# A change to a kernel

A Trainium2 kernel in Tile for eight cores. Each change is traced through the code before it is run; then its result is given, and at the end why.

## The inputs

From the reference program:

~~~python
kernel_name = 'mk_prb_d1_jaxref_r4_b4c94a'
~~~

The reference program's inputs, by name, type and shape, before any split over the cores:

~~~text
L0_attn_x: bfloat16 [4, 2048, 256]
L0_attn_Wq: bfloat16 [256, 256]
L0_attn_bq: bfloat16 [256]
L0_attn_Wk: bfloat16 [256, 256]
L0_attn_bk: bfloat16 [256]
L0_attn_Wv: bfloat16 [256, 256]
L0_attn_bv: bfloat16 [256]
L0_attn_Wp: bfloat16 [256, 256]
L0_attn_bp: bfloat16 [256]
L0_attn_bias_table: bfloat16 [499, 16]
L0_attn_temperature: bfloat16 [1]
L0_ffn_w1: bfloat16 [1024, 256]
L0_ffn_b1: bfloat16 [1024]
L0_ffn_w2: bfloat16 [256, 1024]
L0_ffn_b2: bfloat16 [256]
~~~

## The kernel

This version passes the check below.

~~~python
import numpy as np
import ml_dtypes
import concourse.bass as bass
import concourse.tile as tile
from concourse import mybir
from contextlib import ExitStack
FP = mybir.dt.float32
BF = mybir.dt.bfloat16
ALU = mybir.AluOpType
ACTF = mybir.ActivationFunctionType
AX = mybir.AxisListType
ET = mybir.EngineType
NTOK = 2048
EMB = 256
NH = 16
NHG = 4
NT = 16
WLEN = 768
SLOTS = 3
HEAD_KT = 4
QK_BOUND = 40.0
GUARD_ENGINES = [ET.PE, ET.Activation, ET.DVE]
BIAS_BOUND = 20.0
QB = [(0, 512), (512, 256), (768, 128), (896, 128)]
KORD = [0, 1, 2, 3, 4, 5, 8, 9, 10, 11, 12, 13, 6, 7, 14, 15]
BIAS = {(6, 0): 1, (7, 0): 0, (7, 1): 1, (14, 0): 3, (15, 0): 2, (15, 1): 3}
def input_shard_spec():
    return {"L0_attn_x": (("core_a", "core_b"), None, None)}
def kernel(tc, ins, outs):
    nc = tc.nc
    out = outs[0]
    pid = nc.partition_id()
    half = pid % 2
    ident_np = np.eye(128, dtype=np.float32).astype(ml_dtypes.bfloat16)
    ident_d = nc.inline_tensor(ident_np, name="ident_c")
    flip_d = nc.inline_tensor(np.ascontiguousarray(ident_np[::-1]), name="flip_c")
    scr = nc.dram_tensor("bias_scr", [NH, WLEN], BF)
    scr2 = nc.dram_tensor("bias_scr2", [NH, 512], BF)
    with ExitStack() as st:
        con = st.enter_context(tc.sbuf_pool(name="con", bufs=1))
        wk = st.enter_context(tc.sbuf_pool(name="wk", bufs=2))
        pp = st.enter_context(tc.sbuf_pool(name="pp", bufs=5))
        sqp = st.enter_context(tc.sbuf_pool(name="sqp", bufs=3))
        w1p = st.enter_context(tc.sbuf_pool(name="w1p", bufs=1))
        dr = st.enter_context(tc.tile_pool(name="dr", bufs=1, space=bass.MemoryType.DRAM))
        ps_s = st.enter_context(tc.psum_pool(name="ps_s", bufs=2))
        ps_a = st.enter_context(tc.psum_pool(name="ps_a", bufs=1))
        ps_m = st.enter_context(tc.psum_pool(name="ps_m", bufs=1))
        st.enter_context(tc.manual_schedule(engines={ET.Activation, ET.PE, ET.DVE, ET.Pool}))
        nc.scalar.preload_act_table_set("natural_log_exp_and_others")
        xo = con.tile([128, NT, EMB], BF, name="xo")
        xv = ins["L0_attn_x"][0].rearrange("(i two p) c -> two p i c", two=2, p=128)
        own = xv[bass.ds(half, 1)].rearrange("o p i c -> (o p) i c")
        oth = xv[bass.ds(1 - half, 1)].rearrange("o p i c -> (o p) i c")
        nc.sync.dma_start(out=xo[:, 0:2], in_=own[:, 0:2])
        nc.sync.dma_start(out=xo[:, 2:4], in_=own[:, 2:4])
        wraw = {}
        def load_w(nm, eng):
            t = con.tile([128, 2, EMB], BF, name="raw" + nm)
            eng.dma_start(out=t[:], in_=ins["L0_attn_" + nm].rearrange("(k p) c -> p k c", p=128))
            wraw[nm] = t
        load_w("Wk", nc.scalar)
        load_w("Wq", nc.scalar)
        ident = con.tile([128, 128], BF, name="ident")
        nc.scalar.dma_start(out=ident[:], in_=ident_d[:, :])
        brow = con.tile([1, 3, NH, 32], BF, name="brow")
        nc.gpsimd.memset(brow[:], 0.0)
        nc.gpsimd.memset(brow[:, 1, :, 16:17], 1.0)
        tmp1 = con.tile([128, 1], BF, name="tmp1")
        with nc.allow_non_contiguous_dma(reason="padded bias rows"):
            nc.scalar.dma_start(out=tmp1[:], in_=ins["L0_attn_temperature"][:].partition_broadcast(128))
            for k, nm in enumerate(("bq", "bk", "bv")):
                nc.sync.dma_start(out=brow[:, k, :, 0:16], in_=ins["L0_attn_" + nm].rearrange("(o h d) -> o h d", o=1, d=16))
            nc.sync.dma_start(out=xo[:, 4:8], in_=own[:, 4:8])
            load_w("Wv", nc.sync)
        nc.sync.dma_start(out=xo[:, 8:12], in_=oth[:, 0:4])
        tab = con.tile([128, 4, NH], BF, name="tab")
        tv = ins["L0_attn_bias_table"]
        nc.sync.dma_start(out=xo[:, 12:16], in_=oth[:, 4:8])
        flip = con.tile([128, 128], BF, name="flip")
        wpad = {}
        for nm in ("Wk", "Wq"):
            t = con.tile([128, 2, NH, 32], BF, name="pad" + nm)
            nc.gpsimd.memset(t[:], 0.0)
            wpad[nm] = t
        epsb = con.tile([128, 1], FP, name="epsb")
        nc.vector.memset(epsb[:], 1e-5)
        one1 = con.tile([1, 1], BF, name="one1")
        nc.vector.memset(one1[:], 1.0)
        ones = con.tile([128, 128], BF, name="ones")
        nc.vector.memset(ones[:], 1.0 / 1024.0)
        wz = pp.tile([128, 512], BF, name="P")
        nc.vector.memset(wz[:], 0.0)
        vt = con.tile([128, NT, NH, 32], BF, name="vt")
        nc.gpsimd.memset(vt[:, 0:4, :, 16:32], 1.0)
        nc.gpsimd.memset(vt[:, 4:16, :, 16:32], 1.0)
        wp_pad = con.tile([128, NHG, EMB], BF, name="wp_pad")
        w1n = con.tile([128, 8, EMB], BF, name="w1n")
        w2n = con.tile([128, 2, 1024], BF, name="w2n")
        bpb = con.tile([128, EMB], BF, name="bpb")
        b2b = con.tile([128, EMB], BF, name="b2b")
        b1b = con.tile([128, 8], BF, name="b1b")
        sc = con.tile([128, 1], FP, name="sc")
        bqk = con.tile([128, 3, NHG], FP, name="bqk")
        bqs = con.tile([128, NHG], FP, name="bqs")
        bv_b = con.tile([128, NHG], BF, name="bv_b")
        whl = con.tile([NH, WLEN], BF, name="whl")
        nc.gpsimd.memset(wp_pad[:], 0.0)
        nc.gpsimd.memset(tab[:], 0.0)
        nc.gpsimd.memset(whl[:], 0.0)
        def later_loads():
            nc.sync.dma_start(out=tab[:, 0:3, :], in_=tv[0:384, :].rearrange("(k p) h -> p k h", p=128))
            nc.sync.dma_start(out=tab[0:115, 3, :], in_=tv[384:499, :])
            nc.sync.dma_start(out=flip[:], in_=flip_d[:, :])
            nc.sync.dma_start(out=blk[:], in_=blk_d[:, :])
            nc.sync.dma_start(out=w1n[:], in_=ins["L0_ffn_w1"].rearrange("(t p) c -> p t c", p=128))
            nc.sync.dma_start(out=w2n[:], in_=ins["L0_ffn_w2"].rearrange("(t p) c -> p t c", p=128))
            wpv = ins["L0_attn_Wp"].rearrange("(g j d) c -> j d g c", j=4, d=16)
            for j in range(4):
                nc.sync.dma_start(out=wp_pad[32 * j:32 * j + 16, :, :], in_=wpv[j])
            nc.sync.dma_start(out=bpb[:], in_=ins["L0_attn_bp"][:].partition_broadcast(128))
            nc.sync.dma_start(out=b2b[:], in_=ins["L0_ffn_b2"][:].partition_broadcast(128))
            with nc.allow_non_contiguous_dma(reason="tiny"):
                nc.sync.dma_start(out=b1b[:], in_=ins["L0_ffn_b1"].rearrange("(t p) -> p t", p=128))
        mv = con.tile([128, NT, 2], FP, name="mv")
        rstd = con.tile([128, NT], FP, name="rstd")
        xnT = con.tile([128, 2, NTOK], BF, name="xnT")
        kT = con.tile([128, NHG, NTOK], BF, name="kT")
        qT = con.tile([128, NHG, 1024], BF, name="qT")
        xns = {}
        def stats(i0, n):
            bs = [wk.tile([128, 6], FP, name="bs%d" % k) for k in range(n)]
            for k in range(n):
                nc.vector.bn_stats(bs[k][:], xo[:, i0 + k, :])
                if k:
                    nc.vector.bn_aggr(mv[:, i0 + k - 1, :], bs[k - 1][:])
            nc.vector.bn_aggr(mv[:, i0 + n - 1, :], bs[n - 1][:])
        def ln_rstd(i0, n):
            s = slice(i0, i0 + n)
            nc.scalar.activation(rstd[:, s], mv[:, s, 1], ACTF.Ln, bias=epsb[:])
            nc.scalar.activation(rstd[:, s], rstd[:, s], ACTF.Exp, scale=-0.5)
        def ln_apply(c, zs, eng):
            if c not in xns:
                xns[c] = wk.tile([128, 4, EMB], BF, name="xn")
            for z in zs:
                i = 4 * c + z
                eng.tensor_scalar(xns[c][:, z, :], xo[:, i, :], mv[:, i, 0:1], rstd[:, i:i + 1], op0=ALU.subtract, op1=ALU.mult)
        def transp(c, h):
            pt = ps_m.tile([128, 2, 256], BF, name="M")
            for z in range(2):
                for k in range(2):
                    nc.tensor.transpose(pt[:, k, 128 * z:128 * z + 128], xns[c][:, 2 * h + z, 128 * k:128 * k + 128], ident[:])
            a = 512 * c + 256 * h
            nc.vector.tensor_copy(xnT[:, :, a:a + 256], pt[:])
        def proj_mm(p, nm, g, cs):
            for k in range(2):
                nc.tensor.matmul(p, wpad[nm][:, k, 4 * g:4 * g + 4, :].rearrange("p h d -> p (h d)"), xnT[:, k, cs], start=(k == 0), stop=(k == 1))
        def proj_k(g, a, w):
            p = ps_m.tile([128, w], FP, name="M")
            proj_mm(p[:], "Wk", g, slice(a, a + w))
            nc.vector.tensor_scalar_add(kT[:, g, a:a + w], p[:], bqk[:, 1, g:g + 1])
        def proj_q(g, a, w):
            p = ps_m.tile([128, w], FP, name="M")
            proj_mm(p[:], "Wq", g, slice(a, a + w))
            nc.vector.tensor_scalar(qT[:, g, a:a + w], p[:], bqk[:, 0, g:g + 1], sc[:], op0=ALU.add, op1=ALU.mult)
        def proj_v(i, n=1):
            p = ps_m.tile([128, n, EMB], FP, name="M")
            for z in range(n):
                for k in range(2):
                    nc.tensor.matmul(p[:, z, :], xnT[:, k, 128 * (i + z):128 * (i + z) + 128], wraw["Wv"][:, k, :], start=(k == 0), stop=(k == 1))
            nc.vector.tensor_copy(vt[:, i:i + n, :, 0:16], p[:].rearrange("p z (h d) -> p z h d", d=16))
        biasT = con.tile([128, 4, NH, 128], BF, name="biasT")
        t498 = con.tile([NH, 1], FP, name="t498")
        def bias_prep():
            pb = ps_m.tile([NH, 512], BF, name="M")
            for k in range(4):
                nc.tensor.transpose(pb[:, 128 * k:128 * k + 128], tab[:, k, :], ident[:])
            nc.vector.tensor_copy(t498[:], pb[:, 498:499])
            nc.vector.tensor_scalar(whl[:, 0:499], pb[:, 0:499], t498[:], sc[0:NH, :], op0=ALU.subtract, op1=ALU.mult)
            nc.sync.dma_start(out=scr[:, :], in_=whl[:])
            nc.sync.dma_start(out=scr2[:, :], in_=whl[:, bass.ds(half * 256, 512)])
            sa, sb = scr[:, :], scr2[:, :]
            for blk in range(4):
                if blk < 2:
                    src = bass.AP(sa.tensor, 128 * (1 + 2 * blk), [[1, 128], [WLEN, NH], [1, 128]])
                else:
                    src = bass.AP(sb.tensor, 256 * (blk - 2), [[1, 128], [512, NH], [1, 128]])
                nc.sync.dma_start(out=biasT[:, blk], in_=src)
        alpha1 = con.tile([128, 8], FP, name="alpha1")
        b1 = con.tile([128, 8], FP, name="b1")
        w1T = con.tile([128, 2, 1024], BF, name="w1T")
        w2T = con.tile([128, 8, EMB], BF, name="w2T")
        al2 = con.tile([128, EMB], FP, name="al2")
        hT = con.tile([128, 8, 1024], BF, name="hT")
        base = con.tile([128, 8, EMB], FP, name="base")
        cb = con.tile([128, EMB], FP, name="cb")
        sg = w1p.tile([128, 8, EMB], BF, name="sg")
        w2r = w1p.tile([128, 8, EMB], BF, name="w2r")
        bvr = con.tile([128, NHG, 128], BF, name="bvr")
        def f_alpha(z):
            nc.vector.tensor_reduce(alpha1[:, z:z + 1], w1n[:, z, :], axis=AX.X, op=ALU.add, apply_absolute_value=True)
            if z == 7:
                nc.vector.tensor_scalar_mul(alpha1[:], alpha1[:], 1.0 / EMB)
                nc.vector.tensor_copy(b1[:], b1b[:])
        def f_sign(dst, src, z):
            s = slice(2 * z, 2 * z + 2)
            sl = wk.tile([128, 2, EMB], BF, name="sl")
            nc.vector.tensor_scalar(sg[:, s, :], src[:, s, :], 0.0, None, op0=ALU.is_gt)
            nc.vector.tensor_scalar(sl[:], src[:, s, :], 0.0, None, op0=ALU.is_lt)
            nc.vector.tensor_sub(dst[:, s, :], sg[:, s, :], sl[:])
        def f_w1t(q):
            pt = ps_m.tile([128, 2, 256], BF, name="M")
            for k in range(2):
                for t in range(2):
                    nc.tensor.transpose(pt[:, k, 128 * t:128 * t + 128], sg[:, 2 * q + t, 128 * k:128 * k + 128], ident[:])
            nc.vector.tensor_copy(w1T[:, :, 256 * q:256 * q + 256], pt[:])
        def f_w2t(q):
            pt = ps_m.tile([128, 2, EMB], BF, name="M")
            for t in range(2):
                for d in range(2):
                    nc.tensor.transpose(pt[:, t, 128 * d:128 * d + 128], w2n[:, d, 128 * (2 * q + t):128 * (2 * q + t) + 128], ident[:])
            nc.vector.tensor_copy(w2r[:, 2 * q:2 * q + 2, :], pt[:])
        def f_abs(z):
            s = slice(2 * z, 2 * z + 2)
            nc.vector.tensor_mul(sg[:, s, :], w2T[:, s, :], w2r[:, s, :])
        part = {}
        down_done = set()
        def piece(key, n, z, shape, mm, done):
            if z == 0:
                part[key] = ps_m.tile(shape, FP, name="M")
            mm(part[key], z)
            if z == n - 1:
                done(part.pop(key))
        def f_al2(z):
            def mm(p, z):
                for t in (2 * z, 2 * z + 1):
                    nc.tensor.matmul(p[:], ones[:], sg[:, t, :], start=(t == 0), stop=(t == 7))
            piece("al2", 4, z, [128, EMB], mm, lambda p: nc.vector.tensor_copy(al2[:], p[:]))
        def f_cb(z):
            def mm(p, z):
                for g in (2 * z, 2 * z + 1):
                    nc.tensor.matmul(p[:], bvr[:, g, :], wp_pad[:, g, :], start=(g == 0), stop=(g == NHG - 1))
            def done(p):
                nc.vector.tensor_add(cb[:], p[:], bpb[:])
                nc.vector.tensor_add(cb[:], cb[:], b2b[:])
                for i in range(8):
                    nc.gpsimd.tensor_tensor(base[:, i, :], xo[:, i, :], cb[:], op=ALU.add)
            piece("cb", 2, z, [128, EMB], mm, done)
        def f_up(t, small=False):
            if small:
                ps = [pool.tile([128, 1, 512], FP, name=nm) for pool, nm in ((ps_m, "M"), (ps_a, "acc"))]
            else:
                p = ps_s.tile([128, 2, 512], FP, name="S")
                ps = [p[:, 0:1, :], p[:, 1:2, :]]
            for c in range(2):
                for k in range(2):
                    nc.tensor.matmul(ps[c][:, 0, :], w1T[:, k, 128 * t:128 * t + 128], xnT[:, k, 512 * c:512 * c + 512], start=(k == 0), stop=(k == 1))
            hv = hT[:, t, :].rearrange("p (c f) -> p c f", c=2)
            for o, p in [(hv, p[:])] if not small else [(hv[:, c:c + 1, :], ps[c][:]) for c in range(2)]:
                nc.scalar.activation(o, p, ACTF.Gelu, bias=b1[:, t:t + 1], scale=alpha1[:, t:t + 1])
        def f_down(i, z):
            def mm(p, z):
                for t in range(3 * z, min(8, 3 * z + 3)):
                    nc.tensor.matmul(p[:], hT[:, t, 128 * i:128 * i + 128], w2T[:, t, :], start=(t == 0), stop=(t == 7))
            def done(p):
                down_done.add(i)
                yb = wk.tile([128, EMB], FP, name="yb")
                nc.vector.tensor_mul(yb[:], p[:], al2[:])
                nc.gpsimd.tensor_tensor(base[:, i, :], base[:, i, :], yb[:], op=ALU.add)
            piece("down", 3, z, [128, EMB], mm, done)
        attT = con.tile([128, NHG, 1024], BF, name="attT")
        ob = con.tile([128, 8, EMB], BF, name="ob")
        mask = [16 + (i % 16) for i in range(32)]
        accA = con.tile([128, NHG, 512], FP, name="accA")
        groups = [(0, g, 0, HEAD_KT) for g in range(NHG)]
        groups += [(bi, g, HEAD_KT if bi == 0 else 0, NT) for bi in range(len(QB)) for g in range(NHG)]
        units = []
        for bi, g, n0, n1 in groups:
            m = 512 // QB[bi][1]
            for kg in range(n0 // m, n1 // m):
                for j in range(4):
                    units.append((bi, g, n0, n1, kg, j))
        nb0 = NHG * NT * 4
        tiles = [units[i:min(i + SLOTS, nb0)] for i in range(0, nb0, SLOTS)]
        gelu_at = len(tiles)
        tiles += [units[i:i + SLOTS] for i in range(nb0, len(units), SLOTS)]
        state = {}
        fill = []
        ofill = []
        vfill = []
        blk_np = np.zeros((128, 4, 8), dtype=np.float32)
        for j in range(4):
            blk_np[32 * j:32 * j + 16, j] = 1.0
        blk_d = nc.inline_tensor(blk_np.reshape(128, 32).astype(ml_dtypes.bfloat16), name="blk_c")
        blk = con.tile([128, 32], BF, name="blk")
        nrm = con.tile([128, 2, NHG], BF, name="nrm")
        flag = con.tile([1, 1], mybir.dt.int32, name="flag")
        sqs = {}
        def g_sq(k, g):
            src = (kT, qT)[k][:, g, :]
            w = src.shape[-1]
            sqs[k, g] = sqp.tile([128, 2048], BF, name="sq")
            nc.gpsimd.tensor_tensor(sqs[k, g][:, 0:w], src, src, op=ALU.mult)
        def g_norm(k, g):
            sq, w = sqs.pop((k, g)), (512, 256)[k]
            p = ps_m.tile([128, 512], FP, name="M")
            for c in range(4):
                nc.tensor.matmul(p[32 * c:32 * c + 32, 0:w], blk[:], sq[:, w * c:w * c + w], start=True, stop=True, tile_position=(0, 32 * c))
            nc.vector.tensor_reduce(nrm[:, k, g:g + 1], p[:, 0:w], axis=AX.X, op=ALU.max)
        okf = con.tile([NH, 8], BF, name="okf")
        def g_bias():
            bm = wk.tile([NH, 1], FP, name="bm")
            nc.vector.memset(okf[:], 1.0)
            nc.vector.tensor_reduce(bm[:], whl[:, 0:499], axis=AX.X, op=ALU.max, apply_absolute_value=True)
            nc.vector.tensor_scalar(okf[:, 4:5], bm[:], BIAS_BOUND, None, op0=ALU.is_le)
        def g_heads():
            p = ps_m.tile([NHG, 2, 128], BF, name="M")
            for k in range(2):
                nc.tensor.transpose(p[:, k, :], nrm[:, k, :], ident[:])
            mx = wk.tile([NHG, 2, 4], FP, name="mx")
            nc.vector.tensor_reduce(mx[:], p[:].rearrange("p k (c j r) -> p k j c r", c=4, r=8), axis=AX.XY, op=ALU.max)
            nc.vector.tensor_mul(mx[:, 0, :], mx[:, 0, :], mx[:, 1, :])
            nc.vector.tensor_scalar(okf[0:NHG, 0:4], mx[:, 0, :], QK_BOUND * QK_BOUND, None, op0=ALU.is_le)
        def g_flag():
            pf = ps_m.tile([1, 1], FP, name="M")
            for j in range(4):
                nc.tensor.matmul(pf[:], okf[0:NHG, j:j + 1], okf[0:NHG, 5:6], start=(j == 0), stop=False)
            nc.tensor.matmul(pf[:], okf[:, 4:5], okf[:, 5:6], start=False, stop=True)
            nc.vector.tensor_copy(flag[:], pf[:])
        def true_max(scratch):
            for g in range(NHG):
                for i in range(8):
                    nm = wk.tile([128, 128], BF, name="nm")
                    nc.vector.memset(nm[:], 0.0)
                    for j in range(4):
                        r = slice(32 * j, 32 * j + 32)
                        mx2 = wk.tile([128, 2], FP, name="mx2")
                        for c in range(2):
                            S = scratch[c]
                            for d in range(2):
                                a = 1024 * c + 512 * d
                                nc.tensor.matmul(S[:, d, :], qT[r, g, 128 * i:128 * i + 128], kT[r, g, a:a + 512], start=True, stop=True, tile_position=(32 * j, 0))
                            for (kt, il), b in BIAS.items():
                                if il == i and kt // 8 == c:
                                    a = 128 * (kt % 4)
                                    nc.tensor.matmul(S[:, (kt // 4) % 2, a:a + 128], biasT[:, b, 4 * g + j, :], flip[:], start=False, stop=True, skip_group_check=True)
                            nc.vector.tensor_reduce(mx2[:, c:c + 1], S[:, 0:2, :].rearrange("p d k -> p (d k)"), axis=AX.X, op=ALU.max)
                        a = 32 * j + 16
                        nc.vector.tensor_tensor(mx2[:, 0:1], mx2[:, 0:1], mx2[:, 1:2], op=ALU.max)
                        nc.vector.tensor_scalar_mul(nm[:, a:a + 1], mx2[:, 0:1], -1.0)
                    pt = ps_m.tile([128, 128], BF, name="M")
                    nc.tensor.transpose(pt[:], nm[:], ident[:])
                    qs = qT[:, g, 128 * i:128 * i + 128]
                    nc.vector.tensor_add(qs, pt[:], qs)
        def redo_block0(scratch):
            true_max(scratch)
            redo.append(1)
            for t, tu in enumerate(tiles[:gelu_at]):
                P = emit_exp(tu, emit_S(tu, scratch[t % 2]))
                for key in sorted(set(u[:4] for u in tu), key=groups.index):
                    emit_AV(key, tu, P)
                    while vfill:
                        vfill.pop(0)()
            redo.pop()
            for k in range(2):
                emit_S(tiles[gelu_at + k], scratch[k])
        redo = []
        def norm_piece(bi, g, accs, den, a, w):
            q0, qw = QB[bi]
            nc.vector.reciprocal(den[:, a:a + w], den[:, a:a + w])
            nc.vector.tensor_mul(attT[:, g, q0 + a:q0 + a + w], accs[:, a:a + w], den[:, a:a + w])
            if g == NHG - 1 and a + w == qw and not redo:
                for i in range(q0 // 128, (q0 + qw) // 128):
                    for z in range(2):
                        ofill.append(lambda i=i, z=z: out_tile(i, z))
                ofill.append(lambda: send_block(bi))
        def out_tile(i, z):
            assert i in down_done
            def mm(p, z):
                for g in (2 * z, 2 * z + 1):
                    nc.tensor.matmul(p[:], attT[:, g, 128 * i:128 * i + 128], wp_pad[:, g, :], start=(g == 0), stop=(g == NHG - 1))
            piece("out", 2, z, [128, EMB], mm, lambda p: nc.vector.tensor_add(ob[:, i, :], p[:], base[:, i, :]))
        def send_block(bi):
            q0, qw = QB[bi]
            i0, n = q0 // 128, qw // 128
            last = bi == len(QB) - 1
            if last:
                every = con.tile([128, 8, EMB], BF, name="every%d" % bi)
                src, pat = ob[:, i0, :], "R p c -> S p R c"
            else:
                every = dr.tile([8, n, 128, EMB], BF, name="every%d" % bi)
                src, pat = ob[:, i0:i0 + n, :], "R p i c -> S R i p c"
            with tc.collective(replica_groups=[list(range(8))], shared_outs=[every[:]], sems=1) as cc:
                (recv,) = cc.sems
                inc = cc.remote_dma_broadcast_einops(every[:], src, remote_sem=recv, repeat=pat)
                cc.wait_inc(recv, inc, acquire=[every[:]])
            if last:
                ov = out.rearrange("b (i two p) c -> two i p b c", two=2, p=128)
                ev = every[:].rearrange("p (b two) c -> two p b c", two=2)
                for t, eng in enumerate((nc.sync, nc.scalar)):
                    eng.dma_start(out=ov[t, i0], in_=ev[t])
                return
            ov = out.rearrange("b (i two q r) c -> two i q b (r c)", two=2, q=16, r=8)
            ev = every[:].rearrange("(b two) i (q r) c -> two i q b (r c)", two=2, q=16)
            for t in range(2):
                for i in range(n):
                    nc.sync.dma_start(out=ov[t, i0 + i], in_=ev[t, i])
        def finish_head_group(key):
            bi, g, n0, n1 = key
            q0, qw = QB[bi]
            acc = state.pop(key)
            if n1 < NT:
                nc.vector.tensor_copy(accA[:, g, :], acc[:])
                return
            accs = wk.tile([128, 512], FP, name="accs")
            den = wk.tile([128, 512], FP, name="den")
            if n0 == 0:
                nc.vector.tensor_copy(accs[:, 0:qw], acc[:, 0:qw])
            else:
                nc.vector.tensor_add(accs[:], acc[:], accA[:, g, :])
            nc.vector.stream_shuffle(den[:, 0:qw], accs[:, 0:qw], mask)
            if bi == len(QB) - 1 and g == NHG - 1:
                for q in (vfill, ofill):
                    while q:
                        q.pop(0)()
                nc.scalar.activation(den[:, 0:qw], den[:, 0:qw], ACTF.Ln)
                nc.scalar.activation(den[:, 0:qw], den[:, 0:qw], ACTF.Exp, scale=-1.0)
                nc.vector.tensor_mul(attT[:, g, q0:q0 + qw], accs[:, 0:qw], den[:, 0:qw])
                for z in range(2):
                    out_tile(q0 // 128, z)
                send_block(bi)
                return
            for a in range(0, qw, 64):
                vfill.append(lambda a=a: norm_piece(bi, g, accs, den, a, 64))
        def emit_S(tu, S=None):
            if S is None:
                S = ps_s.tile([128, SLOTS, 512], FP, name="S")
            for z in range(4):
                for s, (bi, g, _, _, kg, j) in enumerate(tu):
                    q0, qw = QB[bi]
                    m = 512 // qw
                    if z >= m:
                        continue
                    r = slice(32 * j, 32 * j + 32)
                    kt = KORD[kg * m + z]
                    nc.tensor.matmul(S[:, s, z * qw:(z + 1) * qw], kT[r, g, 128 * kt:128 * kt + 128], qT[r, g, q0:q0 + qw], start=True, stop=True, tile_position=(32 * j, 0))
            for s, (bi, g, _, _, kg, j) in enumerate(tu):
                q0, qw = QB[bi]
                m = 512 // qw
                for z in range(m):
                    kt = KORD[kg * m + z]
                    for il in range(2):
                        if (kt, il) in BIAS and q0 <= 128 * il < q0 + qw:
                            a = z * qw + 128 * il - q0
                            nc.tensor.matmul(S[:, s, a:a + 128], flip[:], biasT[:, BIAS[(kt, il)], 4 * g + j, :], start=False, stop=True, skip_group_check=True)
            return S
        def emit_exp(tu, S):
            P = pp.tile([128, SLOTS, 512], BF, name="P")
            n = len(tu)
            nc.scalar.activation(P[:, 0:n, :], S[:, 0:n, :], ACTF.Exp)
            return P
        def emit_AV(key, tu, P):
            bi, g, n0, n1 = key
            q0, qw = QB[bi]
            m = 512 // qw
            if key not in state:
                state[key] = ps_a.tile([128, 512], FP, name="acc")
            acc = state[key]
            for z in range(m):
                for s, u in enumerate(tu):
                    if u[:4] != key:
                        continue
                    n, j = u[4] * m + z, u[5]
                    nc.tensor.matmul(acc[32 * j:32 * j + 32, 0:qw], vt[:, KORD[n], 4 * g + j, :], P[:, s, z * qw:(z + 1) * qw], start=(n == n0), stop=(n == n1 - 1), tile_position=(0, 32 * j))
            if any(u[:4] == key and u[4] == n1 // m - 1 and u[5] == 3 for u in tu):
                finish_head_group(key)
                return True
            return False
        def warm_up(n, w=512):
            for _ in range(n):
                nc.tensor.matmul(warm[:, 0:w], ones[:], wz[:, 0:w], start=True, stop=True)
        warm = ps_a.tile([128, 512], FP, name="acc")
        warm_up(15)
        for nm in ("Wk", "Wq"):
            nc.scalar.copy(wpad[nm][:, :, :, 0:16], wraw[nm][:].rearrange("p k (h d) -> p k h d", d=16))
        stats(0, 4)
        ln_rstd(0, 4)
        nc.vector.tensor_scalar(sc[:], tmp1[:], 0.1, 10.0, op0=ALU.max, op1=ALU.min)
        nc.vector.reciprocal(sc[:], sc[:])
        nc.vector.tensor_scalar_mul(sc[:], sc[:], 1.0 / 16.0)
        pbias = ps_m.tile([128, 3, NHG], FP, name="M")
        for k in range(3):
            for g in range(NHG):
                nc.tensor.matmul(pbias[:, k, g:g + 1], brow[:, k, 4 * g:4 * g + 4, :].rearrange("o h d -> o (h d)"), one1[:], start=True, stop=True)
        ln_apply(0, range(4), nc.vector)
        nc.vector.tensor_copy(bqk[:], pbias[:])
        nc.vector.tensor_copy(bv_b[:], pbias[:, 2, :])
        nc.vector.tensor_scalar_mul(bqs[:], bqk[:, 0, :], sc[:])
        pts = [ps_s.tile([128, 512], BF, name="S") for _ in range(2)]
        for z in range(4):
            for k in range(2):
                nc.tensor.transpose(pts[k][:, 128 * z:128 * z + 128], xns[0][:, z, 128 * k:128 * k + 128], ident[:])
        warm_up(2)
        nc.scalar.copy(xnT[:, 1, 0:512], pts[1][:])
        nc.vector.tensor_copy(xnT[:, 0, 0:512], pts[0][:])
        pq = [ps_s.tile([128, 256], FP, name="S") for _ in range(2)]
        pk = ps_m.tile([128, 512], FP, name="M")
        for k in range(2):
            for z in range(2):
                nc.tensor.matmul(pq[z][:], wpad["Wq"][:, k, 0:4, :].rearrange("p h d -> p (h d)"), xnT[:, k, 256 * z:256 * z + 256], start=(k == 0), stop=(k == 1))
        proj_mm(pk[:], "Wk", 0, slice(0, 512))
        warm_up(3)
        stats(4, 2)
        nc.scalar.activation(qT[:, 0, 0:256], pq[0][:], ACTF.Identity, bias=bqs[:, 0:1], scale=sc[:])
        nc.vector.tensor_scalar(qT[:, 0, 256:512], pq[1][:], bqk[:, 0, 0:1], sc[:], op0=ALU.add, op1=ALU.mult)
        nc.vector.tensor_scalar_add(kT[:, 0, 0:128], pk[:, 0:128], bqk[:, 1, 0:1])
        nc.scalar.activation(kT[:, 0, 128:512], pk[:, 128:512], ACTF.Identity, bias=bqk[:, 1, 0:1])
        stats(6, 2)
        later_loads()
        def V(i):
            return lambda: proj_v(i)
        def K(g, a):
            return lambda: proj_k(g, a, 256)
        def Q(g, a):
            return lambda: proj_q(g, a, 256)
        def T(c, h):
            return lambda: transp(c, h)
        def B(i, n):
            return lambda: stats(i, n)
        slot = {
            0: [lambda: proj_v(0, 2), lambda: ln_rstd(4, 4), lambda: ln_apply(1, range(4), nc.gpsimd), B(8, 1)],
            1: [lambda: proj_v(2, 2), B(9, 1)], 2: [Q(1, 0), B(10, 1)], 3: [Q(1, 256), B(11, 1)],
            4: [K(1, 0), B(12, 1)], 5: [T(1, 0), B(13, 1)], 6: [T(1, 1), B(14, 1)], 7: [K(1, 256), B(15, 1)],
            8: [lambda: proj_q(2, 0, 512)], 9: [K(2, 0), lambda: ln_rstd(8, 8)],
            10: [lambda: ln_apply(2, range(4), nc.gpsimd), lambda: ln_apply(3, range(4), nc.gpsimd), K(0, 512)],
            11: [K(0, 768)], 12: [K(2, 256)], 13: [lambda: proj_q(3, 0, 512)], 14: [K(3, 0)], 15: [V(4)],
            16: [V(5), bias_prep], 17: [K(3, 256)], 18: [T(2, 0)], 19: [T(2, 1)], 20: [K(0, 1024)], 21: [K(0, 1280)],
            22: [V(8)], 23: [V(9)], 24: [T(3, 0)], 25: [T(3, 1)], 26: [V(10)], 27: [K(0, 1536)], 28: [V(11)],
            29: [K(0, 1792)], 30: [V(12)], 31: [V(13)], 32: [V(6)], 33: [V(7)], 34: [V(14)], 35: [V(15)],
        }
        def kl(g):
            return [K(g, 256 * c) for c in range(2, 8)]
        def with_sq(fn, k, g):
            def run():
                fn()
                g_sq(k, g)
            return run
        def N(k, g):
            return lambda: g_norm(k, g)
        def klast(g):
            a = kl(g)
            return a[:-1] + [with_sq(a[-1], 0, g)]
        kl1 = klast(1)
        fill += [with_sq(kl1[0], 0, 0)] + kl1[1:] + [lambda q=q: f_w1t(q) for q in range(4)] + [N(0, 0)] + klast(2) + [N(0, 1)]
        fill += [lambda q=q: f_w2t(q) for q in range(4)] + klast(3) + [N(0, 2)]
        def QS(g):
            return with_sq(Q(g, 768), 1, g)
        late = [lambda z=z: f_al2(z) for z in range(4)] + [lambda z=z: f_cb(z) for z in range(2)]
        fill += [Q(0, 512), QS(0), Q(1, 512), QS(1), N(0, 3), Q(2, 512), QS(2), N(1, 0), Q(3, 512), QS(3), N(1, 1)]
        fill += late[0:4] + [N(1, 2), N(1, 3), g_heads] + late[4:] + [g_flag]
        vfill += [lambda z=z: f_sign(sg, w1n, z) for z in range(4)]
        vlate = [g_bias] + [lambda: nc.vector.tensor_copy(bvr[:], bv_b[:].unsqueeze(2).to_broadcast([128, NHG, 128]))] + [lambda z=z: f_alpha(z) for z in range(8)]
        vlate2 = [lambda z=z: f_sign(w2T, w2r, z) for z in range(4)] + [lambda z=z: f_abs(z) for z in range(4)]
        fill2 = [lambda i=i, z=z: f_down(i, z) for i in range(8) for z in range(3)]
        pend = []
        ready = []
        for t, tu in enumerate(tiles):
            if t == gelu_at:
                while fill:
                    fill.pop(0)()
                emit_AV(*pend.pop(0)[1:])
                f_up(0)
                while pend:
                    emit_AV(*pend.pop(0)[1:])
                for u in range(1, 7):
                    f_up(u)
                f_up(7, small=True)
                while vfill:
                    vfill.pop(0)()
                ready = [emit_S(tiles[gelu_at + k]) for k in range(2)]
                nc.scalar.preload_act_table_set("natural_log_exp_and_others")
                safe = nc.values_load(flag[:], engines=GUARD_ENGINES, min_val=0, max_val=2 * NH)
                with tc.If(safe < 4 * NHG + NH, preferred_fallthrough_block=False):
                    redo_block0(ready)
                fill += fill2
            S = ready.pop(0) if ready else emit_S(tu)
            P = emit_exp(tu, S)
            if t == 40:
                vfill += vlate
            if t == 54:
                vfill += vlate2
            closing = any(p[0] <= t - 2 and p[1] != pend[0][1] for p in pend) if pend else False
            if t >= 28 and vfill and not closing:
                vfill.pop(0)()
            done = False
            while pend and pend[0][0] <= t - 2 and not (done and pend[0][1] not in state):
                done = emit_AV(*pend.pop(0)[1:]) or done
            for fn in slot.get(t, []):
                fn()
            if t >= 36 and t not in (gelu_at, gelu_at + 1):
                first = [fill, ofill] if (len(fill) > 12 or "down" in part) else [ofill, fill]
                for q in first:
                    if q:
                        q.pop(0)()
                        break
            for key in sorted(set(u[:4] for u in tu), key=groups.index):
                pend.append((t, key, tu, P))
        while pend:
            emit_AV(*pend.pop(0)[1:])
            while vfill:
                vfill.pop(0)()
            while ofill:
                ofill.pop(0)()
~~~

## The check

Each version is built for the chip and then run in the instruction-level simulator with its race detector on. The run must end, and the outputs must be finite and agree with the reference within bounds. A version can fail by a data race, a semaphore race, a deadlock, NaN or inf, wrong values, a read of memory that it has not written, or a refusal by the build. The simulator fills memory that was never written with NaN and refuses most reads of bytes that still belong to an earlier tile. Tile gives a tile its slot at its first write; tiles of one tag take their slots in the order in which the code first writes them, while other ready work may be reordered; a deadlock over slots is found when the kernel is built.

## Change 1, to the kernel above

~~~diff
--- before.py
+++ after.py
@@ -580,7 +580,7 @@
                 ready = [emit_S(tiles[gelu_at + k]) for k in range(2)]
                 nc.scalar.preload_act_table_set("natural_log_exp_and_others")
                 safe = nc.values_load(flag[:], engines=GUARD_ENGINES, min_val=0, max_val=2 * NH)
-                with tc.If(safe < 4 * NHG + NH, preferred_fallthrough_block=False):
+                with tc.If(safe < 4 * NHG + NH + 1, preferred_fallthrough_block=False):
                     redo_block0(ready)
                 fill += fill2
             S = ready.pop(0) if ready else emit_S(tu)
~~~

### Trace

1. One hunk: the condition `safe < 4 * NHG + NH` becomes `safe < 4 * NHG + NH + 1`. The threshold goes from 32 to 33. No tile, tag, bank, shape or semaphore is declared differently. The body `redo_block0(ready)` is built either way; only whether it runs changes.

2. What values does `safe` take? `g_flag` sums `okf[0:NHG, j:j + 1]` against ones for four j (4 × 4 = 16), then `okf[:, 4:5]` against `okf[:, 5:6]` over 16 rows. The maximum is 32, matching `max_val=2 * NH`. So 32 < 33 holds and every core enters the branch. The question becomes whether the redo is correct when nothing required it.

3. Are its inputs complete? Before the If, all K and Q projections are emitted, `pend` is drained, and `vfill` is drained. V(15) is in slot 35, and tiles before `gelu_at` number 256/3 rounded up = 86. qT, kT, vt and biasT are therefore all written earlier under those names.

4. `true_max`, g=0, i=0, j=0: queries are stationary (32×128) and keys move, so S[:, 0] and S[:, 1] hold 1024 scores for c=0; c=1 uses the other scratch tile. Bias (6,0) goes to d=(6//4)%2=1, a=256, which is key tile 6. The operands `biasT`, `flip` are swapped relative to `emit_S`, giving the transposed layout [query, key]. For i=7 no bias key matches. The max over key tiles 0..15 is covered: c in 0..1, d in 0..1, 512 each.

5. Where does the max go? `nm[:, 32*j+16]` = -max; the transpose puts it on row 32j+16, and `nc.vector.tensor_add(qs, pt[:], qs)` adds it. Is that row otherwise zero in qT? Wq's pad is memset to 0 and `brow` for bq is 0 past 15, so it holds (0+0)·sc = 0. In kT the same row is 1, from `nc.gpsimd.memset(brow[:, 1, :, 16:17], 1.0)` with a zero Wk pad. Scores become s - max. Rounding the max to bf16 shifts every key of a query equally, so softmax cancels it.

6. Could different row tiles hit one bank together? j=1 writes S[:, d] at row tile 32 after j=0 at row tile 0. Between them `tensor_reduce` reads both banks on DVE, and Tile makes the overwrite wait for that read. The Trainium skill's PSUM page calls different row tiles in one bank unsafe; here the reduction separates them. The bias matmul uses all 128 rows, which includes the row group just used, and matmuls complete in program order.

7. Recompute loop: t=0 uses scratch[0], t=1 scratch[1], t=2 scratch[0] again after the exp has read it. t=85 has one unit, and `P[:, 0:n, :]` with n=1 reads only S[:, 0:1]. `state` is empty at entry since every block 0 key was popped by `finish_head_group`, so each acc is allocated afresh on the single ps_a slot. Key order finishes one group before the next is first written; a mixed tile processes sorted keys, so there is no slot cycle.

8. Is output work queued twice? `norm_piece` checks `not redo`, and `redo.append(1)` precedes the loop, while `vfill` is emptied within it. The first pass queued block 0's `out_tile` in `ofill`, but it is emitted only after the If, so it reads the rewritten attT. accA is rewritten by the (0,g,0,4) groups before the (0,g,4,16) groups add it.

9. After the loop, `emit_S(tiles[gelu_at + k], scratch[k])` refills both ready tiles with shifted queries, start=True. Blocks 1 to 3 use the shifted qT as well; denominators come from the ones columns of vt, so they normalise consistently. No later reader needs unshifted qT: `g_sq` and the norms were emitted before.

10. Engines in the branch: PE, Activation and DVE, equal to `GUARD_ENGINES`. The Exp table is preloaded ahead of it. No DMA or collective sits inside, so cores remain matched in their exchanges.

11. Does a comparison always true within its declared bounds trouble the builder? The printed lines do not show this.

12. Weighing: the branch is now always taken, costing time. The riskiest access is the in-place addition to qT row 32j+16, closed by that row being 0 in qT and 1 in kT. No fault was found; a pass is expected.

Verdict before the run: it passes the check (chance of passing: 88 in 100).

### Result

The version failed with a data race.

~~~text
concourse.bass_interp.WorkerRaceCondition: Worker process crashed during simulation: 1 (exit code 1), 2 (exit code 1), 3 (exit code 1), 4 (exit code 1), 5 (exit code 1), 6 (exit code 1), 7 (exit code 1), 8 (exit code 1)
Worker 1 raised bass_rust.PsumBankConflict: PSUM bank conflict (core 0): PE WRITE(S_1849) and the earlier PE WRITE(S_1849) both use PSUM bank 4, partitions 0-31, and nothing orders them: the earlier instruction is PE instruction #1836 and engine PE is only synchronized with PE instructions through #1818. PSUM collision: two Tensor Engine matmuls from different row tiles (stationary operands at SBUF partitions 32 and 0, tiling mode 32x128) write the same PSUM bank quadrant (partitions 0-127 and 0-127) without ordering. The PE array runs different row tiles of one tiling mode concurrently; on tr [cut]
Prior Instruction I-1854 :  PE Matmult out=[dt.float32@S_1849_set+768:[[1536, 128], [1, 256]]] in=[dt.bfloat16@qT_187_set+131584:[[4096, 32], [1, 256]], dt.bfloat16@kT_186_set+262272:[[8192, 32], [1, 128]]] start_tensor_calc=True stop_tensor_calc=True tile_size=(32, 128) tile_position=(32, 0) ldweights=False  layer=timed_kernel
Current Instruction I-1881 :  PE Matmult out=[dt.float32@S_1849_set+512:[[1536, 128], [1, 512]]] in=[dt.bfloat16@kT_186_set+512:[[8192, 32], [1, 512]], dt.bfloat16@qT_187_set:[[4096, 32], [1, 128]]] start_tensor_calc=True stop_tensor_calc=True tile_size=(32, 128) tile_position=(0, 0) ldweights=False  layer=timed_kernel
Prior Instruction Traceback:
File "kernel.py", line 580, in kernel
ready = [emit_S(tiles[gelu_at + k]) for k in range(2)]
File "kernel.py", line 446, in emit_S
nc.tensor.matmul(S[:, s, z * qw:(z + 1) * qw], kT[r, g, 128 * kt:128 * kt + 128], qT[r, g, q0:q0 + qw], start=True, stop=True, tile_position=(32 * j, 0))
~~~

## Trying a fix

Core 0 reports two PE writes to S_1849, PSUM bank 4. The earlier, PE #1836 (I-1854), comes from `ready = [emit_S(...)]`: offset 768, row tile 32, unit j=1 in slot 1. I-1881 writes offset 512 at row tile 0; its operands and 512 columns match the `true_max` matmul with g=0, i=0, j=0, c=0, d=1. Its traceback is not shown and the message is cut. The threshold 33 exceeds the maximum 32, so the branch runs and `true_max` overwrites scores that no other engine has read. PE is synchronized only through #1818. `scratch[1]` has the same slip: its slots hold j=3, 0, 1. A repair of the order must put a wait or an explicit drain between the two uses of each bank, for instance through another engine's access. At the head of `redo_block0` it covers both tiles and costs the untaken path nothing.

~~~diff
--- before.py
+++ after.py
@@ -354,4 +354,7 @@
                     nc.vector.tensor_add(qs, pt[:], qs)
         def redo_block0(scratch):
+            for S in scratch:
+                for s in range(SLOTS):
+                    nc.vector.memset(S[:, s, :], 0.0)
             true_max(scratch)
             redo.append(1)
~~~

Each DVE memset waits for the PE writes to its bank, and the first `true_max` matmul there waits for the memset, so the row tiles no longer overlap. The scores lost are rebuilt at the end of `redo_block0`. Later reuse follows a `tensor_reduce` or an Exp. FP zeros are legal in PSUM, `start=True` overwrites them, and no space is added. The remaining risk is that the redo, whose run stopped early, hides another ordering or value fault. Chance of passing: 77 in 100.

The patched version passed the check.

The pass confirms that a DVE write in each inherited bank orders the handover, and that the redo then ends with values within bounds; the patched version was not run on a chip. It cures the fault and keeps the change. The try's "must" for "each bank" asks too much: only slot 1 of `scratch[0]` and slot 0 of `scratch[1]` change row tile at their first rewrite. Slot 0 of `scratch[0]` and slot 1 of `scratch[1]` are left by j = 0 and rewritten by j = 0. Slot 2 needs no clear: in both tiles its first rewrite uses the same row tile. So "Later reuse follows a `tensor_reduce` or an Exp" is false there: that rewrite follows only the memset. No run left the unneeded clears out.

## Why change 1 failed

The deciding rule is in the message and the Trainium skill's PSUM page: software must order writes from different row tiles of one tiling mode into one bank and quadrant. PE queue order does not do it. Before the change the test was `safe < 32`, so with `safe` at 32 (likely, for these inputs) the branch was skipped and each scratch tile was read by its exp before any rewrite.

On a chip, overlapping writes would raise `PSUM_COLLISION` or give wrong sums. Eight matmuls and a branch lie between this pair, so whether they overlap is not settled.

The trace in hindsight. Step 6 went wrong. It asked the right question, quoted the right hazard, and closed it with "here the reduction separates them". That holds between j = 0 and j = 1 inside `true_max`. It assumed that the first write of `true_max` meets a bank with no unread write from another row tile.

The argument `ready` shows otherwise: `emit_S` writes slot s from the row tile of its unit's j, and `emit_exp` on those two tiles is issued only after the If. With `nb0` = 256 the first unit has j = 0, so slot 1 already holds j = 1.

Step 8 looked at what the first pass leaves queued in `ofill`, but no step looked at what `emit_S` leaves in the scratch banks. Step 2's arithmetic decided that the branch runs, and it holds. Step 12 named the wrong riskiest access. The patched version ran the redo to its end, and no second fault showed.

To carry over. When a change makes a rarely taken branch run, trace the first matmul in each PSUM bank that the branch inherits: if the last writer used another row tile and no other engine accessed the bank since, PE queue order alone does not make the rewrite safe.
